# Waits between the GpSimd setup clears in the fused adaptive-mix and LoRA FFN kernel

A Trainium2 kernel in raw Bass, reviewed for correctness before it was run.

## The reference

~~~python
import numpy as np
import jax
import jax.numpy as jnp
def _softmax(x, axis=-1):
    return jax.nn.softmax(x, axis=axis)
def _gelu(x):
    return jax.nn.gelu(x, approximate=True)
def _silu(x):
    return jax.nn.silu(x)
def _sigmoid(x):
    return jax.nn.sigmoid(x)
def _layernorm(x, axis=-1, eps=1e-05):
    m = jnp.mean(x, axis=axis, keepdims=True)
    v = jnp.var(x, axis=axis, keepdims=True)
    return (x - m) / jnp.sqrt(v + eps)
def _scatter_add(tgt, idx, src, axis=0):
    return tgt.at[idx].add(src)
def _segment_sum(src, seg, n):
    return jax.ops.segment_sum(src, seg, n)
kernel_name = 'mk_adaln_ffn_d1_seqx_r4_7d5846'
def setup_inputs(seed: int=0):
    np.random.seed(seed)
    _w = jnp.asarray
    def _rec_inputs():
        import jax
        import jax.numpy as jnp
        _rk = jax.random.key(seed)
        x = -0.000125 + 0.9999 * jax.random.normal(jax.random.fold_in(_rk, 1), (64, 64, 1024), jnp.float32)
        _lenS = 64 - jax.random.randint(jax.random.fold_in(_rk, 7), (64,), 0, max(1, 64 // 4) + 1, jnp.int32)
        _lenS2 = 64 - jax.random.randint(jax.random.fold_in(_rk, 8), (64,), 0, max(1, 64 // 4) + 1, jnp.int32)
        cond_128 = 0.0061147 + 1.02565 * jax.random.normal(jax.random.fold_in(_rk, 11), (64, 128), jnp.float32)
        return (x, cond_128)
    x, cond_128 = _rec_inputs()
    def _L0_cond_setup():
        import jax, jax.numpy as jnp
        import numpy as np
        K = 8
        T = 1.0
        D_EMBD = 128
        IN_C = 64
        OUT_C = 64
        BS = 32
        H = 1024
        HID = 128
        key = jax.random.key(seed)
        ks = jax.random.split(key, 10)
        s = lambda fan_in: 1.0 / np.sqrt(fan_in)
        return {'x': jax.random.normal(ks[0], (BS, IN_C, H), dtype=jnp.float32), 'embedding': jax.random.normal(ks[1], (BS, D_EMBD), dtype=jnp.float32), 'W0': jax.random.normal(ks[2], (D_EMBD, HID), dtype=jnp.float32) * s(D_EMBD), 'b0': jnp.zeros((HID,), dtype=jnp.float32), 'W1': jax.random.normal(ks[3], (HID, HID), dtype=jnp.float32) * s(HID), 'b1': jnp.zeros((HID,), dtype=jnp.float32), 'W2': jax.random.normal(ks[4], (HID, K), dtype=jnp.float32) * s(HID), 'b2': jnp.zeros((K,), dtype=jnp.float32), 'weight': jax.random.normal(ks[5], (K, OUT_C, IN_C, 1), dtype=jnp.float32) * s(IN_C), 'bias_k': jax.random.normal(ks[6], (K, OUT_C), dtype=jnp.float32) * 0.1}
    _L0_cond_all = _L0_cond_setup()
    _L0_cond_in = {k: v for k, v in _L0_cond_all.items() if k in ('W0', 'b0', 'W1', 'b1', 'W2', 'b2', 'weight', 'bias_k')}
    del _L0_cond_all
    def _L0_ffn_setup():
        import jax, jax.numpy as jnp
        import numpy as np
        LORA_RANK = 16
        LORA_ALPHA = 16
        LORA_SCALE = LORA_ALPHA / LORA_RANK
        key = jax.random.key(seed)
        k1, k2, k3, k4, k5 = jax.random.split(key, 5)
        B, S, D_IN, D_OUT, N_LORA, R = (8, 512, 1024, 1024, 3, LORA_RANK)
        std = 1.0 / np.sqrt(D_IN)
        x = jax.random.normal(k1, (B, S, D_IN), dtype=jnp.float32)
        weight = jax.random.truncated_normal(k2, -3.0, 3.0, (D_OUT, D_IN), dtype=jnp.float32) * std
        bias = jax.random.normal(k3, (D_OUT,), dtype=jnp.float32) * 0.01
        lora_A = jax.random.normal(k4, (N_LORA, R, D_IN), dtype=jnp.float32) * std
        lora_B = jax.random.normal(k5, (N_LORA, D_OUT, R), dtype=jnp.float32) * 0.02
        lora_start_indices = jnp.arange(4, dtype=jnp.int64) * 2
        return {'x': x, 'weight': weight, 'bias': bias, 'lora_A': lora_A, 'lora_B': lora_B, 'lora_start_indices': lora_start_indices}
    _L0_ffn_all = _L0_ffn_setup()
    _L0_ffn_in = {k: v for k, v in _L0_ffn_all.items() if k in ('weight', 'bias', 'lora_A', 'lora_B', 'lora_start_indices')}
    del _L0_ffn_all
    return {'x': x, 'cond_128': cond_128, 'L0_cond_W0': _L0_cond_in['W0'], 'L0_cond_b0': _L0_cond_in['b0'], 'L0_cond_W1': _L0_cond_in['W1'], 'L0_cond_b1': _L0_cond_in['b1'], 'L0_cond_W2': _L0_cond_in['W2'], 'L0_cond_b2': _L0_cond_in['b2'], 'L0_cond_weight': _L0_cond_in['weight'], 'L0_cond_bias_k': _L0_cond_in['bias_k'], 'L0_ffn_weight': _L0_ffn_in['weight'], 'L0_ffn_bias': _L0_ffn_in['bias'], 'L0_ffn_lora_A': _L0_ffn_in['lora_A'], 'L0_ffn_lora_B': _L0_ffn_in['lora_B'], 'L0_ffn_lora_start_indices': _L0_ffn_in['lora_start_indices']}
def reference(x, cond_128, L0_cond_W0, L0_cond_b0, L0_cond_W1, L0_cond_b1, L0_cond_W2, L0_cond_b2, L0_cond_weight, L0_cond_bias_k, L0_ffn_weight, L0_ffn_bias, L0_ffn_lora_A, L0_ffn_lora_B, L0_ffn_lora_start_indices):
    import jax
    import jax.numpy as jnp
    def _L0_cond_ref(x, embedding, W0, b0, W1, b1, W2, b2, weight, bias_k):
        import jax, jax.numpy as jnp
        import numpy as np
        K = 8
        T = 1.0
        D_EMBD = 128
        IN_C = 64
        OUT_C = 64
        BS = 32
        H = 1024
        HID = 128
        h = jax.nn.gelu(embedding @ W0 + b0, approximate=False)
        h = jax.nn.gelu(h @ W1 + b1, approximate=False)
        att = jax.nn.softmax((h @ W2 + b2) / T, axis=-1)
        agg_w = jnp.einsum('bk,koi->boi', att, weight[..., 0])
        agg_b = att @ bias_k
        out = jnp.einsum('boi,bih->boh', agg_w, x) + agg_b[:, :, None]
        return out
    def _L0_ffn_ref(x, weight, bias, lora_A, lora_B, lora_start_indices):
        import jax, jax.numpy as jnp
        import numpy as np
        LORA_RANK = 16
        LORA_ALPHA = 16
        LORA_SCALE = LORA_ALPHA / LORA_RANK
        y = jnp.einsum('bsd,od->bso', x, weight) + bias
        B = x.shape[0]
        seg = jnp.searchsorted(lora_start_indices, jnp.arange(B), side='right') - 1
        adapter_idx = jnp.clip(seg - 1, 0, lora_A.shape[0] - 1)
        A = lora_A[adapter_idx]
        Bw = lora_B[adapter_idx]
        lo = jnp.einsum('bsr,bor->bso', jnp.einsum('bsd,brd->bsr', x, A), Bw) * LORA_SCALE
        use_lora = (seg > 0)[:, None, None]
        return y + jnp.where(use_lora, lo, jnp.zeros((), dtype=y.dtype))
    x = x + _L0_ffn_ref(_L0_cond_ref(x, cond_128, L0_cond_W0, L0_cond_b0, L0_cond_W1, L0_cond_b1, L0_cond_W2, L0_cond_b2, L0_cond_weight, L0_cond_bias_k), L0_ffn_weight, L0_ffn_bias, L0_ffn_lora_A, L0_ffn_lora_B, L0_ffn_lora_start_indices)
    return x
_drawn_inputs = setup_inputs
def setup_inputs(seed=0):
    import zlib
    import numpy as np
    out = dict(_drawn_inputs(seed))
    spreads = {'L0_cond_b0': (0.0, 0.593), 'L0_cond_b1': (0.0, 0.343), 'L0_cond_b2': (0.0, 0.315)}
    factors = {'L0_ffn_bias': 6.031}
    for name, (base, spread) in spreads.items():
        noise = np.random.default_rng([zlib.crc32(name.encode()), seed]).standard_normal(out[name].shape)
        drawn = base * np.exp(spread * noise) if base else spread * noise
        out[name] = jnp.asarray(drawn.astype(out[name].dtype))
    for name, factor in factors.items():
        out[name] = (out[name] * factor).astype(out[name].dtype)
    return out
~~~

## The kernel before

This version failed with a data race:

~~~text
RaceCondition: Serialization hazard (Pool instruction with Q7 core 2 writing SBUF partitions 32-47 then Pool instruction with Q7 core 0 writing SBUF partitions 32-47): the earlier instruction is Pool instruction #13 and engine Pool is only synchronized with Pool instructions through #9 when the current instruction issues; two Q7 cores both reading, or both writing, the same 16 SBUF partitions at the same time can corrupt data and hang the Pool engine (seen on trn2 hardware). Make the Pool engine wait for the earlier instruction's completion before it issues the current one.
Earlier instruction:
I-177 :  PL Memset out=[dt.float32@a_parts_set:[[1024, 128], [1, 1024]]] mode=Const constant=0  update:S[parts_cleared]++1
Current instruction:
I-178 :  PL Memset out=[dt.float32@t_parts_set+16384:[[512, 32], [1, 512]]] mode=Const constant=1065353216  update:S[parts_cleared]++1
~~~

~~~python
from contextlib import ExitStack
import concourse.bass as bass
from concourse import mybir
BATCH = 64
CHAN = 64
HID = 1024
EMB = 128
NMIX = 8
NLORA = 3
RANK = 16
P = 128
NPAIR = P // CHAN
TILES = BATCH // NPAIR
KC = HID // P
HALF = 512
NH = HID // HALF
LR = NLORA * RANK
LOW = 64
SLOTS = 4
GROUP = 2
GROWS = GROUP * P
BANK_KC = HALF // P
NBANK = KC // BANK_KC
REP = P // NMIX
OG = CHAN // REP
T_CHUNK = 1
def adaln_ffn(nc, x, cond_t, w0, b0, w1, b1, w2, b2, mixw, bias_k, w_t, ffn_bias, lora_a_t, lora_b_t, starts, out):
    F32 = mybir.dt.float32
    F32R = mybir.dt.float32r
    I32 = mybir.dt.int32
    ALU = mybir.AluOpType
    ACT = mybir.ActivationFunctionType
    AX_X = mybir.AxisListType.X
    agg_b_dram = nc.dram_tensor("agg_b_scratch", [BATCH, CHAN], F32, kind="Internal").ap()
    ctx = ExitStack()
    with ctx:
        def sb(name, shape, dt=F32):
            return ctx.enter_context(nc.sbuf_tensor(name, shape, dt))
        def ps(name, shape):
            return ctx.enter_context(nc.psum_tensor(name, shape, F32))
        def sem(name):
            return ctx.enter_context(nc.semaphore(name))
        w_hi = sb("w_hi", [P, KC, HID], F32R)
        w_lo = sb("w_lo", [P, KC, HID], F32R)
        w_stage = sb("w_stage", [P, SLOTS, HID])
        x_tile = sb("x_tile", [P, SLOTS, HID])
        u_hi = sb("u_hi", [P, SLOTS // GROUP, KC, GROWS], F32R)
        u_lo = sb("u_lo", [P, SLOTS // GROUP, KC, GROWS], F32R)
        u_sum = sb("u_sum", [P, NBANK, BANK_KC, P])
        out_tile = sb("out_tile", [P, 2, HID])
        mix_blk = sb("mix_blk", [P, TILES, P])
        agg_b_all = sb("agg_b_all", [P, BATCH * CHAN])
        a_stage = sb("a_stage", [P, KC, LR])
        a_parts = sb("a_parts", [P, KC, P], F32R)
        b_stage = sb("b_stage", [P, HID])
        b_hi = sb("b_hi", [P, HID], F32R)
        b_lo = sb("b_lo", [P, HID], F32R)
        t_low_a = sb("t_low_a", [LR, GROWS])
        t_sum = sb("t_sum", [LR, GROWS])
        t_masked = sb("t_masked", [LR, GROWS])
        t_parts = sb("t_parts", [P, 2, GROWS], F32R)
        cond_sb = sb("cond_sb", [EMB, BATCH])
        w0_sb = sb("w0_sb", [EMB, P])
        w1_sb = sb("w1_sb", [P, P])
        w2_sb = sb("w2_sb", [P, NMIX])
        b0_sb = sb("b0_sb", [P, 1])
        b1_sb = sb("b1_sb", [P, 1])
        b2_sb = sb("b2_sb", [BATCH, NMIX])
        h1 = sb("h1", [P, BATCH])
        h2 = sb("h2", [P, BATCH])
        logits = sb("logits", [BATCH, NMIX])
        top = sb("top", [BATCH, 1])
        neg_top = sb("neg_top", [BATCH, 1])
        expd = sb("expd", [BATCH, NMIX])
        exp_sum = sb("exp_sum", [BATCH, 1])
        exp_inv = sb("exp_inv", [BATCH, 1])
        att_rep = sb("att_rep", [BATCH, REP, NMIX])
        att_t = sb("att_t", [P, BATCH])
        att_diag = sb("att_diag", [P, REP, BATCH])
        diag = sb("diag", [P, REP])
        ident = sb("ident", [BATCH, BATCH])
        mixw_sb = sb("mixw_sb", [P, OG, 2, CHAN])
        bias_k_sb = sb("bias_k_sb", [NMIX, CHAN])
        agg_b_sb = sb("agg_b_sb", [BATCH, CHAN])
        starts_i = sb("starts_i", [LR, 2], I32)
        starts_f = sb("starts_f", [LR, 2])
        batch_i = sb("batch_i", [LR, BATCH], I32)
        batch_f = sb("batch_f", [LR, BATCH])
        want = sb("want", [LR, 2])
        mask_a = sb("mask_a", [LR, BATCH])
        mask_b = sb("mask_b", [LR, BATCH])
        mask = sb("mask", [LR, BATCH])
        out_ps = [[ps(f"out_ps{i}{h}", [P, HALF]) for h in range(NH)] for i in range(2)]
        mix_ps = [ps(f"mix_ps{h}", [P, BANK_KC, P]) for h in range(NBANK)]
        t_ps = ps("t_ps", [P, GROWS])
        cond_ps = ps("cond_ps", [P, HALF])
        setup_ps = [out_ps[0][0], out_ps[0][1], out_ps[1][0], out_ps[1][1]]
        x_in = [sem(f"x_in{s}") for s in range(SLOTS)]
        w_in = [sem(f"w_in{s}") for s in range(SLOTS)]
        cond_in = sem("cond_in")
        w1_in = sem("w1_in")
        w2_in = sem("w2_in")
        mixw_in = sem("mixw_in")
        bias_k_in = sem("bias_k_in")
        starts_in = sem("starts_in")
        a_in = sem("a_in")
        b_in = sem("b_in")
        consts_made = sem("consts_made")
        consts_used = sem("consts_used")
        b_cleared = sem("b_cleared")
        h1_summed = sem("h1_summed")
        h1_ready = sem("h1_ready")
        h2_summed = sem("h2_summed")
        h2_ready = sem("h2_ready")
        logits_summed = sem("logits_summed")
        logits_ready = sem("logits_ready")
        top_ready = sem("top_ready")
        exp_ready = sem("exp_ready")
        soft = sem("soft")
        att_ready = sem("att_ready")
        att_t_summed = sem("att_t_summed")
        att_t_ready = sem("att_t_ready")
        diag_ready = sem("diag_ready")
        agg_b_summed = sem("agg_b_summed")
        agg_b_ready = sem("agg_b_ready")
        agg_b_out = sem("agg_b_out")
        agg_b_in = sem("agg_b_in")
        mixw_summed = sem("mixw_summed")
        mixw_used = sem("mixw_used")
        blk_cleared = sem("blk_cleared")
        blk_even = sem("blk_even")
        blk_odd = sem("blk_odd")
        starts_ready = sem("starts_ready")
        mask_parts = sem("mask_parts")
        mask_ready = sem("mask_ready")
        parts_cleared = sem("parts_cleared")
        w_hi_ready = sem("w_hi_ready")
        w_lo_ready = sem("w_lo_ready")
        a_hi_ready = sem("a_hi_ready")
        a_lo_ready = sem("a_lo_ready")
        b_hi_ready = sem("b_hi_ready")
        b_lo_ready = sem("b_lo_ready")
        mix_done = sem("mix_done")
        u_summed = sem("u_summed")
        u_hi_ready = sem("u_hi_ready")
        u_lo_ready = sem("u_lo_ready")
        t_done = sem("t_done")
        t_low_copied = sem("t_low_copied")
        t_summed = sem("t_summed")
        t_masked_ready = sem("t_masked_ready")
        t_hi_ready = sem("t_hi_ready")
        t_lo_ready = sem("t_lo_ready")
        tile_done = sem("tile_done")
        tile_added = sem("tile_added")
        stored = [sem(f"stored{i}") for i in range(2)]
        block = ctx.enter_context(nc.Block())
        def all_steps(engine, step):
            for s in range(SLOTS):
                step(s, s)
            with engine.Fori(1, TILES // SLOTS - 1) as turn:
                for s in range(SLOTS):
                    step(turn * SLOTS + s, s)
            for s in range(SLOTS):
                step(TILES - SLOTS + s, s)
        def is_first(j, count):
            return isinstance(j, int) and j < count
        def has_next(j):
            return not isinstance(j, int) or j + GROUP < TILES
        def uses_before(j, s, ring):
            return (j - s % ring) // ring if isinstance(j, int) else (j - s % ring) // ring
        @block.sync
        def _(sp):
            sp.dma_start(cond_sb[:], cond_t).then_inc(cond_in, 16)
            sp.dma_start(w0_sb[:], w0).then_inc(cond_in, 16)
            for s in range(GROUP):
                sp.dma_start(x_tile[:, s, :], x[s]).then_inc(x_in[s], 16)
            for c in range(KC):
                if c >= SLOTS:
                    sp.wait_ge(w_hi_ready, c - SLOTS + 1)
                    sp.wait_ge(w_lo_ready, c - SLOTS + 1)
                sp.dma_start(w_stage[:, c % SLOTS, :], w_t[c]).then_inc(w_in[c % SLOTS], 16)
            for s in range(GROUP, SLOTS):
                sp.dma_start(x_tile[:, s, :], x[s]).then_inc(x_in[s], 16)
            def step(j, s):
                sp.wait_ge(tile_added, j + 1)
                sp.dma_start(out[j], out_tile[:, s % 2, :]).then_inc(stored[s % 2], 16)
                if not isinstance(j, int) or j + SLOTS < TILES:
                    sp.dma_start(x_tile[:, s, :], x[j + SLOTS]).then_inc(x_in[s], 16)
            all_steps(sp, step)
            for i in range(2):
                sp.wait_ge(stored[i], 16 * TILES // 2)
        @block.gpsimd
        def _(pool):
            pool.memset(diag[:], 1.0).then_inc(consts_used, 1)
            pool.wait_ge(consts_used, 1)
            pool.affine_select(out=diag[:], in_=diag[:], compare_op=ALU.is_ge, fill=0.0, base=0,
                               pattern=[[-NMIX, REP]], channel_multiplier=1).then_inc(consts_used, 1)
            pool.wait_ge(consts_used, 2)
            pool.affine_select(out=diag[:], in_=diag[:], compare_op=ALU.is_ge, fill=0.0, base=NMIX - 1,
                               pattern=[[NMIX, REP]], channel_multiplier=-1).then_inc(consts_made, 1)
            pool.memset(ident[:], 0.0).then_inc(consts_used, 1)
            pool.wait_ge(consts_used, 3)
            pool.affine_select(out=ident[:], in_=ident[:], compare_op=ALU.not_equal, fill=1.0, base=0,
                               pattern=[[-1, BATCH]], channel_multiplier=1).then_inc(consts_made, 1)
            pool.dma_start(bias_k_sb[:], bias_k).then_inc(bias_k_in, 16)
            pool.memset(mix_blk[:], 0.0).then_inc(blk_cleared, 1)
            pool.memset(a_parts[:].bitcast(F32), 0.0).then_inc(parts_cleared, 1)
            pool.memset(t_parts[LR - RANK:LOW, :, :].bitcast(F32), 1.0).then_inc(parts_cleared, 1)
            pool.memset(t_parts[P - 32:P, :, :].bitcast(F32), 0.0).then_inc(parts_cleared, 1)
            pool.iota(batch_i[:], [[1, BATCH]], 0, 0).then_inc(consts_made, 1)
            pool.memset(want[:], 1.0).then_inc(consts_used, 1)
            pool.wait_ge(consts_used, 4)
            pool.affine_select(out=want[:, 0:1], in_=want[:, 0:1], compare_op=ALU.is_ge, fill=0.0,
                               base=RANK - 1, pattern=[[0, 1]], channel_multiplier=-1).then_inc(consts_made, 1)
            pool.affine_select(out=want[:, 1:2], in_=want[:, 1:2], compare_op=ALU.is_ge, fill=0.0,
                               base=-RANK, pattern=[[0, 1]], channel_multiplier=1).then_inc(consts_used, 1)
            pool.wait_ge(consts_used, 5)
            pool.affine_select(out=want[:, 1:2], in_=want[:, 1:2], compare_op=ALU.is_ge, fill=0.0,
                               base=2 * RANK - 1, pattern=[[0, 1]], channel_multiplier=-1).then_inc(consts_made, 1)
        @block.scalar
        def _(act):
            act.dma_start(b0_sb[:], b0).then_inc(cond_in, 16)
            act.dma_start(w1_sb[:], w1).then_inc(w1_in, 16)
            act.dma_start(b1_sb[:], b1).then_inc(w1_in, 16)
            act.dma_start(w2_sb[:], w2).then_inc(w2_in, 16)
            act.dma_start(b2_sb[:], b2.to_broadcast([BATCH, NMIX])).then_inc(w2_in, 16)
            for half in range(2):
                act.dma_start(mixw_sb[:, :, half, :], mixw).then_inc(mixw_in, 16)
            act.dma_start(starts_i[:, 0:1], starts[2:3, :].to_broadcast([LR, 1])).then_inc(starts_in, 16)
            act.dma_start(starts_i[0:RANK, 1:2], starts[1:2, :].to_broadcast([RANK, 1])).then_inc(starts_in, 16)
            act.dma_start(starts_i[RANK:LR, 1:2], starts[3:4, :].to_broadcast([LR - RANK, 1])).then_inc(starts_in, 16)
            act.dma_start(a_stage[:], lora_a_t).then_inc(a_in, 16)
            act.wait_ge(b_cleared, 1)
            act.dma_start(b_stage[0:LR, :], lora_b_t).then_inc(b_in, 16)
            act.dma_start(b_stage[LR:LR + 1, :], ffn_bias).then_inc(b_in, 16)
            act.dma_start(b_stage[LOW:LOW + LR, :], lora_b_t).then_inc(b_in, 16)
            act.wait_ge(h1_summed, 1)
            act.activation(h1[:], cond_ps[:, 0:BATCH], ACT.Gelu, bias=b0_sb[:, 0:1]).then_inc(h1_ready, 1)
            act.wait_ge(h2_summed, 1)
            act.activation(h2[:], cond_ps[:, BATCH:2 * BATCH], ACT.Gelu, bias=b1_sb[:, 0:1]).then_inc(h2_ready, 1)
            act.wait_ge(top_ready, 1)
            act.activation(expd[:], logits[:], ACT.Exp, bias=neg_top[:, 0:1],
                           accum_out=exp_sum[:, 0:1]).then_inc(exp_ready, 1)
            act.wait_ge(agg_b_summed, 1)
            act.activation(agg_b_sb[:], cond_ps[0:BATCH, 256:256 + CHAN], ACT.Copy).then_inc(agg_b_ready, 1)
            act.wait_ge(agg_b_ready, 1)
            act.dma_start(agg_b_dram, agg_b_sb[:]).then_inc(agg_b_out, 16)
            act.wait_ge(agg_b_out, 16)
            act.dma_start(agg_b_all[:], agg_b_dram.rearrange("(a b) c -> a (b c)", a=1)
                          .to_broadcast([P, BATCH * CHAN])).then_inc(agg_b_in, 16)
            def w_high(c):
                act.wait_ge(w_in[c % SLOTS], 16 * (c // SLOTS + 1))
                act.activation(w_hi[:, c, :], w_stage[:, c % SLOTS, :], ACT.Copy).then_inc(w_hi_ready, 1)
            def blk_odd_part(n):
                act.wait_ge(mixw_summed, n + 1)
                q, h = n // 2, n % 2
                lo = CHAN + q * REP + h * REP // 2
                act.activation(mix_blk[CHAN:P, :, lo:lo + REP // 2].rearrange("p t o -> p o t"),
                               setup_ps[n % 4][CHAN:P, :].rearrange("p (o t b) -> p o t b", b=2, t=TILES)[:, :, :, 1],
                               ACT.Copy).then_inc(blk_odd, 1)
            act.wait_ge(blk_cleared, 1)
            for n in range(2 * OG):
                w_high(n)
                blk_odd_part(n)
            def u_high(j, s):
                for h in range(NBANK):
                    act.wait_ge(u_summed, NBANK * j + h + 1)
                    act.activation(u_hi[:, s // GROUP, h * BANK_KC:(h + 1) * BANK_KC, (s % GROUP) * P:(s % GROUP + 1) * P],
                                   u_sum[:, h, :, :], ACT.Copy).then_inc(u_hi_ready, 1)
            for j in range(GROUP):
                u_high(j, j)
            act.wait_ge(parts_cleared, 3)
            act.wait_ge(a_in, 16)
            act.activation(a_parts[:, :, 0:LR], a_stage[:], ACT.Copy).then_inc(a_hi_ready, 1)
            act.wait_ge(b_in, 48)
            act.activation(b_hi[:], b_stage[:], ACT.Copy).then_inc(b_hi_ready, 1)
            def step(j, s):
                if s % GROUP == 0:
                    g = j // GROUP if isinstance(j, int) else j // GROUP
                    act.wait_ge(t_done, g + 1)
                    act.activation(t_low_a[:], t_ps[LOW:LOW + LR, :], ACT.Copy).then_inc(t_low_copied, 1)
                    act.wait_ge(t_masked_ready, g + 1)
                    act.activation(t_parts[0:LR, s // GROUP, :], t_masked[:], ACT.Copy).then_inc(t_hi_ready, 1)
                if has_next(j):
                    u_high(j + GROUP, (s + GROUP) % SLOTS)
            all_steps(act, step)
        @block.vector
        def _(dve):
            dve.memset(b_stage[:], 0.0).then_inc(b_cleared, 1)
            def w_low(c):
                dve.wait_ge(w_hi_ready, c + 1)
                dve.tensor_tensor(w_lo[:, c, :], w_stage[:, c % SLOTS, :], w_hi[:, c, :].bitcast(F32),
                                  ALU.subtract).then_inc(w_lo_ready, 1)
            dve.wait_ge(logits_summed, 1)
            dve.wait_ge(w2_in, 32)
            dve.tensor_tensor(logits[:], cond_ps[0:BATCH, 128:128 + NMIX], b2_sb[:], ALU.add).then_inc(logits_ready, 1)
            dve.wait_ge(logits_ready, 1)
            dve.reduce_max(top[:], logits[:], AX_X).then_inc(soft, 1)
            dve.wait_ge(soft, 1)
            dve.tensor_scalar(neg_top[:], top[:], -1.0, None, ALU.mult).then_inc(top_ready, 1)
            dve.wait_ge(exp_ready, 1)
            dve.reciprocal(exp_inv[:], exp_sum[:]).then_inc(soft, 1)
            dve.wait_ge(soft, 2)
            dve.tensor_scalar(att_rep[:], expd[:].unsqueeze(1).to_broadcast([BATCH, REP, NMIX]),
                              exp_inv[:, 0:1], None, ALU.mult).then_inc(att_ready, 1)
            dve.wait_ge(att_t_summed, 1)
            dve.tensor_copy(att_t[:], cond_ps[:, 192:192 + BATCH]).then_inc(att_t_ready, 1)
            dve.wait_ge(consts_made, 5)
            dve.wait_ge(att_t_ready, 1)
            dve.tensor_tensor(att_diag[:], att_t[:].unsqueeze(1).to_broadcast([P, REP, BATCH]),
                              diag[:].unsqueeze(2).to_broadcast([P, REP, BATCH]), ALU.mult).then_inc(diag_ready, 1)
            w_low(0)
            dve.wait_ge(starts_in, 48)
            dve.tensor_copy(starts_f[:], starts_i[:]).then_inc(starts_ready, 1)
            dve.tensor_copy(batch_f[:], batch_i[:]).then_inc(starts_ready, 1)
            dve.wait_ge(starts_ready, 2)
            dve.tensor_scalar(mask_a[:], batch_f[:], starts_f[:, 0:1], want[:, 0:1], ALU.is_lt, ALU.is_equal).then_inc(mask_parts, 1)
            dve.tensor_scalar(mask_b[:], batch_f[:], starts_f[:, 1:2], want[:, 1:2], ALU.is_lt, ALU.is_equal).then_inc(mask_parts, 1)
            dve.wait_ge(mask_parts, 2)
            dve.tensor_tensor(mask[:], mask_a[:], mask_b[:], ALU.mult).then_inc(mask_ready, 1)
            dve.wait_ge(blk_cleared, 1)
            for n in range(2 * OG):
                dve.wait_ge(mixw_summed, n + 1)
                q, h = n // 2, n % 2
                lo = q * REP + h * REP // 2
                dve.tensor_copy(mix_blk[0:CHAN, :, lo:lo + REP // 2].rearrange("p t o -> p o t"),
                                setup_ps[n % 4][0:CHAN, :].rearrange("p (o t b) -> p o t b", b=2, t=TILES)[:, :, :, 0]).then_inc(blk_even, 1)
                if n in (1, 3, 5):
                    w_low(n // 2 + 1)
            def u_sums(j, s):
                for h in range(NBANK):
                    dve.wait_ge(mix_done, NBANK * j + h + 1)
                    rows = agg_b_all[:, bass.ts(j, P)].unsqueeze(1).to_broadcast([P, BANK_KC, P])
                    dve.tensor_tensor(u_sum[:, h, :, :], mix_ps[h][:], rows, ALU.add).then_inc(u_summed, 1)
            def u_lows(j, s):
                for h in range(NBANK):
                    dve.wait_ge(u_hi_ready, NBANK * j + h + 1)
                    part = (slice(None), s // GROUP, slice(h * BANK_KC, (h + 1) * BANK_KC),
                            slice((s % GROUP) * P, (s % GROUP + 1) * P))
                    dve.tensor_tensor(u_lo[part], u_sum[:, h, :, :], u_hi[part].bitcast(F32),
                                      ALU.subtract).then_inc(u_lo_ready, 1)
            dve.wait_ge(agg_b_in, 16)
            for j in range(GROUP):
                u_sums(j, j)
                u_lows(j, j)
            for c in range(SLOTS, KC):
                w_low(c)
            dve.wait_ge(a_hi_ready, 1)
            dve.tensor_tensor(a_parts[:, :, LOW:LOW + LR], a_stage[:], a_parts[:, :, 0:LR].bitcast(F32),
                              ALU.subtract).then_inc(a_lo_ready, 1)
            dve.wait_ge(b_hi_ready, 1)
            dve.tensor_tensor(b_lo[:], b_stage[:], b_hi[:].bitcast(F32), ALU.subtract).then_inc(b_lo_ready, 1)
            def add_x(j, s):
                dve.wait_ge(tile_done, j + 1)
                if not is_first(j, 2):
                    dve.wait_ge(stored[s % 2], (j // 2) * 16 if isinstance(j, int) else (j - s % 2) * 8)
                for h in range(NH):
                    cols = slice(h * HALF, (h + 1) * HALF)
                    last = dve.tensor_tensor(out_tile[:, s % 2, cols], out_ps[s % 2][h][:], x_tile[:, s, cols], ALU.add)
                last.then_inc(tile_added, 1)
            def step(j, s):
                if not is_first(j, 1):
                    add_x(j - 1, (s - 1) % SLOTS)
                if s % GROUP == 0:
                    g = j // GROUP
                    dve.wait_ge(t_low_copied, g + 1)
                    dve.tensor_tensor(t_sum[:], t_ps[0:LR, :], t_low_a[:], ALU.add).then_inc(t_summed, 1)
                    dve.wait_ge(t_summed, g + 1)
                    own = mask[:, bass.ts(j // GROUP, GROUP * NPAIR)].unsqueeze(2).to_broadcast([LR, GROUP * NPAIR, CHAN])
                    dve.tensor_tensor(t_masked[:].rearrange("p (b c) -> p b c", c=CHAN),
                                      t_sum[:].rearrange("p (b c) -> p b c", c=CHAN), own,
                                      ALU.mult).then_inc(t_masked_ready, 1)
                    dve.wait_ge(t_hi_ready, g + 1)
                    dve.tensor_tensor(t_parts[LOW:LOW + LR, s // GROUP, :], t_masked[:],
                                      t_parts[0:LR, s // GROUP, :].bitcast(F32), ALU.subtract).then_inc(t_lo_ready, 1)
                if has_next(j):
                    u_sums(j + GROUP, (s + GROUP) % SLOTS)
                    u_lows(j + GROUP, (s + GROUP) % SLOTS)
            all_steps(dve, step)
            add_x(TILES - 1, SLOTS - 1)
        @block.tensor
        def _(pe):
            pe.wait_ge(cond_in, 48)
            pe.matmul(cond_ps[:, 0:BATCH], w0_sb[:], cond_sb[:], start=True, stop=True).then_inc(h1_summed, 1)
            pe.wait_ge(w1_in, 32)
            pe.wait_ge(h1_ready, 1)
            pe.matmul(cond_ps[:, BATCH:2 * BATCH], w1_sb[:], h1[:], start=True, stop=True).then_inc(h2_summed, 1)
            pe.wait_ge(w2_in, 32)
            pe.wait_ge(h2_ready, 1)
            pe.matmul(cond_ps[0:BATCH, 128:128 + NMIX], h2[:], w2_sb[:], start=True, stop=True).then_inc(logits_summed, 1)
            pe.wait_ge(consts_made, 2)
            pe.wait_ge(att_ready, 1)
            pe.matmul(cond_ps[:, 192:192 + BATCH], att_rep[:].rearrange("b g k -> b (g k)"), ident[:],
                      start=True, stop=True).then_inc(att_t_summed, 1)
            pe.wait_ge(att_t_ready, 1)
            pe.wait_ge(bias_k_in, 16)
            pe.matmul(cond_ps[0:BATCH, 256:256 + CHAN], att_t[0:NMIX, :], bias_k_sb[:],
                      start=True, stop=True).then_inc(agg_b_summed, 1)
            pe.wait_ge(mixw_in, 32)
            pe.wait_ge(diag_ready, 1)
            for n in range(2 * OG):
                if n >= 4:
                    pe.wait_ge(blk_even, n - 3)
                    pe.wait_ge(blk_odd, n - 3)
                q, h = n // 2, n % 2
                pe.matmul(setup_ps[n % 4][:], mixw_sb[:, q, :, :].rearrange("p a i -> p (a i)"),
                          att_diag[:, h * REP // 2:(h + 1) * REP // 2, :].rearrange("p g b -> p (g b)"),
                          start=True, stop=True).then_inc(mixw_summed, 1)
            def mix_chunk(j, s, c):
                h, k = c // BANK_KC, c % BANK_KC
                if k == 0:
                    if c == 0:
                        if isinstance(j, int):
                            pe.wait_ge(x_in[s], 16 * (j // SLOTS + 1))
                        else:
                            pe.wait_ge(x_in[s], (j - s + SLOTS) * (16 // SLOTS))
                    if not is_first(j, 1):
                        pe.wait_ge(u_summed, NBANK * (j - 1) + h + 1)
                mm = pe.matmul(mix_ps[h][:, k, :], x_tile[:, s, c * P:(c + 1) * P], mix_blk[:, j, :],
                               start=True, stop=True)
                if k == BANK_KC - 1:
                    mm.then_inc(mix_done, 1)
            pe.wait_ge(blk_even, 2 * OG)
            pe.wait_ge(blk_odd, 2 * OG)
            for j in range(GROUP):
                for c in range(KC):
                    mix_chunk(j, j, c)
            def main_chunk(s, c, first_tile):
                lhs = (slice(None), s // GROUP, c, slice((s % GROUP) * P, (s % GROUP + 1) * P))
                if first_tile:
                    pe.wait_ge(w_hi_ready, c + 1)
                    pe.wait_ge(w_lo_ready, c + 1)
                for u_part, w_part in ((u_hi, w_hi), (u_hi, w_lo), (u_lo, w_hi)):
                    for h in range(NH):
                        pe.matmul(out_ps[s % 2][h][:], u_part[lhs], w_part[:, c, h * HALF:(h + 1) * HALF],
                                  start=(c == 0 and u_part is u_hi and w_part is w_hi), stop=False)
            def lora_down(g, parity):
                if not isinstance(g, int) or g > 0:
                    pe.wait_ge(t_summed, g)
                else:
                    pe.wait_ge(a_hi_ready, 1)
                    pe.wait_ge(a_lo_ready, 1)
                pe.wait_ge(u_lo_ready, NBANK * GROUP * (g + 1))
                for c in range(KC):
                    for u_part in (u_hi, u_lo):
                        mm = pe.matmul(t_ps[:], a_parts[:, c, :], u_part[:, parity, c, :],
                                       start=(c == 0 and u_part is u_hi), stop=(c == KC - 1 and u_part is u_lo))
                mm.then_inc(t_done, 1)
            def lora_up(j, s, first_tile):
                if first_tile:
                    pe.wait_ge(b_hi_ready, 1)
                    pe.wait_ge(b_lo_ready, 1)
                if s % GROUP == 0:
                    pe.wait_ge(t_hi_ready, j // GROUP + 1)
                    pe.wait_ge(t_lo_ready, j // GROUP + 1)
                lhs = t_parts[:, s // GROUP, (s % GROUP) * P:(s % GROUP + 1) * P]
                for part in (b_hi, b_lo):
                    for h in range(NH):
                        mm = pe.matmul(out_ps[s % 2][h][:], lhs, part[:, h * HALF:(h + 1) * HALF],
                                       start=False, stop=part is b_lo)
                mm.then_inc(tile_done, 1)
            def step(j, s):
                first_tile = is_first(j, 1)
                pe.wait_ge(u_lo_ready, NBANK * (j + 1))
                if not is_first(j, 2):
                    pe.wait_ge(tile_added, j - 1)
                for c in range(KC):
                    main_chunk(s, c, first_tile)
                    if c == T_CHUNK and s % GROUP == 0:
                        lora_down(j // GROUP, s // GROUP)
                    if c < KC // 2 and has_next(j):
                        for m in range(2):
                            mix_chunk(j + GROUP, (s + GROUP) % SLOTS, 2 * c + m)
                lora_up(j, s, first_tile)
            all_steps(pe, step)
def kernel(**inputs):
    import numpy as np
    import concourse.bacc as bacc
    from concourse.bass_utils import run_bass_kernel_spmd
    def layout(a, shape, axes):
        return np.ascontiguousarray(np.transpose(np.reshape(a, shape), axes))
    i = {name: np.asarray(a) for name, a in inputs.items()}
    arrays = {
        "x": i["x"].reshape(TILES, P, HID),
        "cond_t": layout(i["cond_128"], (BATCH, EMB), (1, 0)),
        "w0": i["L0_cond_W0"],
        "b0": i["L0_cond_b0"].reshape(P, 1),
        "w1": i["L0_cond_W1"],
        "b1": i["L0_cond_b1"].reshape(P, 1),
        "w2": i["L0_cond_W2"],
        "b2": i["L0_cond_b2"].reshape(1, NMIX),
        "mixw": layout(i["L0_cond_weight"], (NMIX, OG, REP, CHAN), (2, 0, 1, 3)).reshape(P, OG, CHAN),
        "bias_k": i["L0_cond_bias_k"],
        "w_t": layout(i["L0_ffn_weight"], (HID, KC, P), (1, 2, 0)),
        "ffn_bias": i["L0_ffn_bias"].reshape(1, HID),
        "lora_a_t": layout(i["L0_ffn_lora_A"], (LR, KC, P), (2, 1, 0)),
        "lora_b_t": layout(i["L0_ffn_lora_B"], (NLORA, HID, RANK), (0, 2, 1)).reshape(LR, HID),
        "starts": i["L0_ffn_lora_start_indices"].reshape(NLORA + 1, 1),
    }
    arrays = {name: np.ascontiguousarray(a) for name, a in arrays.items()}
    nc = bacc.Bacc("TRN2", target_bir_lowering=False, num_devices=1)
    args = {name: nc.dram_tensor(f"in_{name}", a.shape, mybir.dt.from_np(a.dtype), kind="ExternalInput").ap()
            for name, a in arrays.items()}
    out = nc.dram_tensor("out", (TILES, P, HID), mybir.dt.float32, kind="ExternalOutput").ap()
    adaln_ffn(nc, out=out, **args)
    r = run_bass_kernel_spmd(nc, [{f"in_{name}": a for name, a in arrays.items()}], core_ids=[0])
    return r.results[0]["out"].reshape(BATCH, CHAN, HID)
~~~

## The change

The kernel mixes each batch's channels with attention-weighted matrices, runs the 1024×1024 FFN with hi/lo float32r splits plus a masked LoRA path, and adds the residual. This version makes GpSimd wait for each large setup clear before issuing the next, because `t_parts` is cleared from partitions 32 and 96 while the neighbouring clears start at partition 0. The lower bound of the ones region is now written as `32`. The rest of the pipeline is unchanged.

~~~diff
--- before.py
+++ after.py
@@ -203,11 +203,15 @@
             pool.affine_select(out=ident[:], in_=ident[:], compare_op=ALU.not_equal, fill=1.0, base=0,
                                pattern=[[-1, BATCH]], channel_multiplier=1).then_inc(consts_made, 1)
             pool.dma_start(bias_k_sb[:], bias_k).then_inc(bias_k_in, 16)
             pool.memset(mix_blk[:], 0.0).then_inc(blk_cleared, 1)
+            pool.wait_ge(blk_cleared, 1)
             pool.memset(a_parts[:].bitcast(F32), 0.0).then_inc(parts_cleared, 1)
-            pool.memset(t_parts[LR - RANK:LOW, :, :].bitcast(F32), 1.0).then_inc(parts_cleared, 1)
+            pool.wait_ge(parts_cleared, 1)
+            pool.memset(t_parts[32:LOW, :, :].bitcast(F32), 1.0).then_inc(parts_cleared, 1)
+            pool.wait_ge(parts_cleared, 2)
             pool.memset(t_parts[P - 32:P, :, :].bitcast(F32), 0.0).then_inc(parts_cleared, 1)
+            pool.wait_ge(parts_cleared, 3)
             pool.iota(batch_i[:], [[1, BATCH]], 0, 0).then_inc(consts_made, 1)
             pool.memset(want[:], 1.0).then_inc(consts_used, 1)
             pool.wait_ge(consts_used, 4)
             pool.affine_select(out=want[:, 0:1], in_=want[:, 0:1], compare_op=ALU.is_ge, fill=0.0,
~~~

## The check

The check is the build for the chip, then a run in the instruction-level simulator with its race detector on. The run must end, and the outputs must be finite and agree with the reference within bounds. The ways it can end:

A. it passes
B. a data race: two accesses to the same memory (SBUF, PSUM or DRAM) that nothing orders, a PSUM bank conflict among them
C. a semaphore race: a wait that different increments can meet, or an increment or clear that is not ordered with a wait and can change what the wait sees
D. deadlock or hang: instructions wait on each other for ever, whether the build finds the cycle, the simulator stops, or the run times out
E. NaN or inf turns up in an output or on the way
F. wrong values: finite, but they differ from the reference by more than the check allows
G. a read of memory that was never written or still holds another tile's data, or an access out of bounds
H. the build refuses the kernel: no space, an operand or instruction that the hardware rules do not allow, or a check of the builder such as low-precision accumulation
I. the chip stops the program with an error

## The review, before the run

**GpSimd clears (the changed area).** The earlier tool message shows that a Pool instruction starting at partition 32 puts Q7 core 0 on partitions 32–47, which core 2 owns in an instruction starting at 0. The start partition therefore changes at three points.
- `a_parts` (start 0) to `t_parts[32:LOW]` is now separated by `pool.wait_ge(parts_cleared, 1)`.
- `t_parts[32:LOW]` to `t_parts[P - 32:P]` is separated by the wait for 2.
- `t_parts[P - 32:P]` back to `iota` at 0 is separated by the wait for 3.

Waiting for `a_parts` also covers the earlier unwaited `ident` select and the `mix_blk` clear, since Pool's synchronisation advances along its own order. Everything after `iota` starts at partition 0, so its core mapping is constant. `LR - RANK` was 48 − 16 = 32, so the memset region is unchanged.

**Pool semaphores.** `parts_cleared` reaches 3, and ScalarE waits for 3. `consts_used` reaches 1, 2, 3, 4, 5 against matching waits. `consts_made` gets diag, ident, iota and two selects, which is 5. TensorE waits for 2 and VectorE for 5. Pool waits only on its own work, so the added waits cannot close a cycle.

**`t_parts` contents.** Rows 0–47 come from ScalarE and 64–111 from VectorE. Rows 48–63 stay 1.0 and 112–127 stay 0. `b_stage` row 48 is the bias; rows 49–63 and 112–127 are zero from the memset. No row is unwritten. VectorE's write over the cleared rows 96–111 follows `t_hi_ready`, which follows `act.wait_ge(parts_cleared, 3)`.

**Weight staging.** `w_high(4)` needs `w_low(0)`; `w_high(5..7)` need `w_low(1..3)`, issued at n = 1, 3, 5. TensorE's n = 5 needs only `blk_even` 2 and `blk_odd` 2. No cycle.

**Setup PSUM.** Matmul n ≥ 4 waits for `blk_even` and `blk_odd` at n − 3, so the bank's old contents have been read. VectorE reads partitions 0–63 and ScalarE 64–127 of one bank. The Trainium skill's PSUM page says different quadrants do not collide. The first main matmul follows waits for 8 of each.

**Main ring.** Tile j+2's `u_hi` and `u_lo` reuse tile j−2's slot. VectorE's `u_sums(j+2)` follows `add_x(j-1)`, which waits for `tile_done` j, so TensorE has finished with that slot. `mix_ps[h]` is guarded by `u_summed` at 2(j−1)+h+1. `out_ps` is guarded by `tile_added` at j−1, and `t_ps` by `t_summed` at g, which follows `t_low_copied`. `lora_down(g)` needs tile j+1's `u_lo`, made in VectorE step j−1.

**DMA counts.** `x_in` inside the loop waits for (j−s+4)·4, equal to 16(j//4+1). The last `add_x(31)` waits for 240, which is 15 odd stores. SP ends at 256 for each parity. Semaphores shared by concurrent loads (`cond_in`, `b_in`, `starts_in`) are waited at their full totals.

**Layouts and mask.** `mixw` rows are (r, k), and `diag` keeps p//8 = r. Column (g, b) is therefore output channel 16q+8h+g, matching `lo`. The mask gives adapter 0 for starts[1] ≤ b < starts[2], adapter 1 up to starts[3], and adapter 2 beyond.

**Numerics.** Three hi/lo products are accumulated; only lo·lo is dropped. `start=True` fires once per output bank, and interleaved matmuls use other banks.

**Least trusted place.** `u_sums(j+1)` overwrites `u_sum` right after `u_lows(j)` reads it, with no VectorE completion wait. ScalarE's reads are covered by `u_hi_ready`. What remains is a same-engine write-after-read on VectorE, which the Trainium skill's pages describe as a strict FIFO that drains between operations. The other VectorE read-after-write pairs checked have a wait, such as `soft`, `t_summed` or `starts_ready`.

The earlier run stopped in setup, so the main loop rests on this trace alone. The build had already accepted all other code.

Chances: A 80, B 8, C 2, D 2, E 1, F 4, G 1, H 1, I 1.

Forecast: A

## The result

The version failed with a data race.

~~~text
RaceCondition: Single-core race (core 0)
WRITE(u_sum) without proper synchronization with prior op READ(u_sum) which is DVE instruction #28, but this WRITE is only synchronized with DVE instructions through #27.
Prior Instruction I-437 : DVE TensorTensor wait:S[u_hi_ready]>=1 out=[dt.float32r@u_lo_set:[[4096, 128], [256, 4], [1, 128]]] in=[dt.float32@u_sum_set:[[1024, 128], [1, 512]], dt.float32@u_hi_set:[[4096, 128], [256, 4], [1, 128]]] op=AluOpType.subtract  update:S[u_lo_ready]++1
Current Instruction I-441 : DVE TensorTensor wait:S[mix_done]>=3 out=[dt.float32@u_sum_set:[[1024, 128], [1, 512]]] in=[dt.float32@mix_ps0_set:[[512, 128], [1, 512]], dt.float32@agg_b_all_set+128:[[4096, 128], [0, 4], [1, 128]]] op=AluOpType.add  update:S[u_summed]++1
~~~

## The repair

A later version passed the same check. Against the failing version:

~~~diff
--- before.py
+++ after.py
@@ -334,6 +334,8 @@
             def u_sums(j, s):
                 for h in range(NBANK):
                     dve.wait_ge(mix_done, NBANK * j + h + 1)
+                    if not is_first(j, 1):
+                        dve.wait_ge(u_lo_ready, NBANK * (j - 1) + h + 1)
                     rows = agg_b_all[:, bass.ts(j, P)].unsqueeze(1).to_broadcast([P, BANK_KC, P])
                     dve.tensor_tensor(u_sum[:, h, :, :], mix_ps[h][:], rows, ALU.add).then_inc(u_summed, 1)
             def u_lows(j, s):
@@ -368,6 +370,9 @@
                 if s % GROUP == 0:
                     g = j // GROUP
                     dve.wait_ge(t_low_copied, g + 1)
+                    if not is_first(j, 1):
+                        dve.wait_ge(t_masked_ready, g)
+                        dve.wait_ge(t_lo_ready, g)
                     dve.tensor_tensor(t_sum[:], t_ps[0:LR, :], t_low_a[:], ALU.add).then_inc(t_summed, 1)
                     dve.wait_ge(t_summed, g + 1)
                     own = mask[:, bass.ts(j // GROUP, GROUP * NPAIR)].unsqueeze(2).to_broadcast([LR, GROUP * NPAIR, CHAN])
~~~

## Which parts matter

Each of these was run through the same check:

- only the part of the repair at lines 337 to 337 (from `rows = agg_b_all[:, bass.ts(j, P)].unsqueeze(1).to_broadcast([P, BANK_`) of the failing version: passed the check
- only the part of the repair at lines 371 to 371 (from `dve.tensor_tensor(t_sum[:], t_ps[0:LR, :], t_low_a[:], ALU.add).then_i`) of the failing version: failed with a data race, as before

## Why

**The fault.** `u_sum` holds one slot per bank `h`, with no second copy per tile. Every tile rewrites it in `u_sums`, and two engines read it. ScalarE reads it in `u_high`. VectorE reads it in `u_lows`, with the subtraction that ends `.then_inc(u_lo_ready, 1)`. The next tile's `u_sums` waits only for `dve.wait_ge(mix_done, NBANK * j + h + 1)`. Nothing there says that VectorE's own earlier read has completed.

**Counting to the message.** VectorE issues 25 instructions before the tile loop:
- 14 from the `b_stage` memset to `mask`, with `w_low(0)` among them
- 8 even-half copies
- 3 `w_low` calls at n = 1, 3 and 5

`u_sums(0, 0)` is then #26 and #27. `u_lows(0, 0)` is #28 and #29. The first half of `u_sums(1, 1)` is #30, and its wait is 2·1 + 0 + 1 = 3, the `mix_done>=3` in the message.

Before #30, VectorE has waited for `u_hi_ready` at 2, ahead of #29. ScalarE makes that increment after waiting for `u_summed` at 2, which #27 raises. That gives "synchronized with DVE instructions through #27".

`mix_done` at 3 adds nothing newer. For the first bank of tile 1, TensorE's `mix_chunk` waits on VectorE only for `u_summed` at 1, which is #26. The reader #28 raises `u_lo_ready`, and no wait before #30 leads back to it. Program order on VectorE did not count for the detector here.

**Relation to the change.** These lines were present in the version before. VectorE waits for `consts_made` at 5 ahead of #8, and that total needs Pool to pass the three clears. The clears therefore ran, and this older race came next.

**Other trips, by reading only.** In an odd step j, `u_sums` of tile j+2 follows `u_lows` of tile j+1. The newest `u_lo_ready` value reached through `tile_done` or `mix_done` is 2j + 2, while that read's first half is count 2j + 3. So odd steps have the same gap. Even steps are covered, because `t_low_copied` follows `t_done`, and `lora_down` waits for 2j + 4.

**The repair.** The added `dve.wait_ge(u_lo_ready, NBANK * (j - 1) + h + 1)` names exactly the previous tile's read of the same bank half. For #30 it is 1, which is #28. Only `u_lows` raises that semaphore, in order and earlier on the same queue, so the wait adds no cycle. It is a real completion order, not a silencing of the checker. This part alone passed.

The waits for `t_masked_ready` and `t_lo_ready` before `t_sum` did not help: that part alone failed as before. They repeat order that already exists. The earlier read of `t_sum` is covered because `t_hi_ready` follows ScalarE's wait for `t_masked_ready`. The earlier read of `t_masked` is covered because `tile_done` follows TensorE's wait for `t_lo_ready`.

The evidence does not show whether a wait in the prologue alone would pass; that was not run.

## On a chip

Probably only the checker objects, though no run on a chip is shown. The Trainium skill's VectorE page describes a pipeline that normally empties before the next operation starts, and its measured same-engine failures are reads after writes, while this is a write after a read. The same page says the drain is not a data-visibility fence and that some next operations start earlier, so it does not prove this order safe.

## The review in hindsight

The review found the exact place. It wrote that `u_sums(j+1)` overwrites `u_sum` "right after `u_lows(j)` reads it, with no VectorE completion wait", and it named this the least trusted place. It then gave B only 8 and forecast A.

The step that went wrong was closing the suspicion with "a strict FIFO that drains between operations". That argues about the chip, while the check was a race detector. The VectorE page also warns that the drain is a start-to-start gap and not a visibility fence.

The printed Pool message already showed the detector using such a rule within one engine: order is what the engine has been synchronised through, not program order. That example concerned Q7 cores, but its wording, "only synchronized with Pool instructions through #9", invited the same count for VectorE. The kernel also waits on VectorE's own results elsewhere, as in `dve.wait_ge(soft, 1)`.

Following `u_lo_ready` to its waiters would have settled it. The only ones are TensorE's, and neither leads back to VectorE before `u_sums(1, 1)`. The review limited its last check to "read-after-write pairs", which left out other same-engine write-after-read pairs.

The Pool trace was right.

## What to carry to other kernels

For each buffer that an engine reads and later rewrites itself, find a wait or an explicit drain that orders the rewrite after the completion of that read; this race detector does not accept program order on VectorE as one. Check write-after-read as well as read-after-write, and follow the semaphore raised by the last reader, not the one raised by the producer. When a change clears a race reported in setup, trace the code behind it as if it had never run. A place found with no completion wait should move the forecast for a check that includes a race detector, even where the pipeline may be harmless on the chip.
